# A change to a kernel

A Trainium2 kernel in raw Bass. Each change is traced through the code before it is run; then its result is given, and at the end why.

## The inputs

From the reference program:

~~~python
kernel_name = 'mk_adaln_d2_jaxref_r8_7abfa1'
~~~

The reference program's inputs, by name, type and shape:

~~~text
L0_attn_x: float32 [1, 1024, 256]
L0_attn_Wq: float32 [256, 256]
L0_attn_bq: float32 [256]
L0_attn_Wk: float32 [256, 256]
L0_attn_bk: float32 [256]
L0_attn_Wv: float32 [256, 256]
L0_attn_bv: float32 [256]
L0_attn_Wg: float32 [256, 256]
L0_attn_bg: float32 [256]
L0_attn_Wo: float32 [256, 256]
L0_attn_bo: float32 [256]
L0_ffn_gate_W_packed: int32 [2048, 128]
L0_ffn_gate_scales: float32 [2048, 8]
L0_ffn_up_W_packed: int32 [2048, 128]
L0_ffn_up_scales: float32 [2048, 8]
L0_ffn_down_W_packed: int32 [256, 1024]
L0_ffn_down_scales: float32 [256, 64]
L0_c: float32 [1, 256]
L0_wmod: float32 [256, 1536]
L1_attn_Wq: float32 [256, 256]
L1_attn_bq: float32 [256]
L1_attn_Wk: float32 [256, 256]
L1_attn_bk: float32 [256]
L1_attn_Wv: float32 [256, 256]
L1_attn_bv: float32 [256]
L1_attn_Wo: float32 [256, 256]
L1_attn_bo: float32 [256]
L1_ffn_ln1_w: float32 [256]
L1_ffn_ln2_w: float32 [256]
L1_ffn_Wq: float32 [256, 256]
L1_ffn_Wk: float32 [256, 256]
L1_ffn_Wv: float32 [256, 256]
L1_ffn_Wo: float32 [256, 256]
L1_ffn_A: float32 [256, 16]
L1_ffn_B: float32 [16, 1024]
L1_ffn_W_in_base: float32 [1024, 256]
L1_ffn_W_up_base: float32 [1024, 256]
L1_ffn_W_down: float32 [256, 1024]
L1_c: float32 [1, 256]
L1_wmod: float32 [256, 1536]
~~~

## The kernel

This version passes the check below. Parts that the changes do not touch are left out, as marked.

~~~python
from contextlib import ExitStack
import numpy as np
import concourse.bass as bass
from concourse import mybir
ALU = mybir.AluOpType
ACT = mybir.ActivationFunctionType
AX = mybir.AxisListType.X
F32 = mybir.dt.float32
F32R = mybir.dt.float32r
BF16 = mybir.dt.bfloat16
I32 = mybir.dt.int32
U16 = mybir.dt.uint16
P = 128
T = 1024
D = 256
H = 16
DH = D // H
NT = T // P
KC = D // P
HALF = 512
NH = T // HALF
CHUNK = 64
F0, F1 = 2048, 1024
FC = (F0 // P, F1 // P)
FC_BASE = (0, F0 // P)
R = 16
VW = P + 8
PARTS_ROWS = 96
NEG = -1.0e30
GROUPS = H // 4
BLOCKS = [(g, c) for c in range(NH) for g in range(GROUPS)]
def p1_banks():
    banks = []
    for blk, (g, c) in enumerate(BLOCKS):
        for ch in range(c + 1):
            for qt in range(4 * c, 4 * c + 4):
                w = min(HALF, (qt + 1) * P - ch * HALF)
                k = HALF // w
                for h0 in range(0, 4, k):
                    banks.append((blk, g, c, qt, ch, w, h0, k))
    return banks
BANKS = p1_banks()
BANKS_END = [max(i for i, x in enumerate(BANKS) if x[0] == blk) + 1 for blk in range(len(BLOCKS))]
STEPS = [(blk, g, c, kt) for blk, (g, c) in enumerate(BLOCKS) for kt in range(4 * c + 4)]
STEPS_END = [max(i for i, x in enumerate(STEPS) if x[0] == blk) + 1 for blk in range(len(BLOCKS))]
FULL = [blk for blk, (g, c) in enumerate(BLOCKS) if c == 1]
SPARE = len(STEPS) - 12
def p2_cols(c, kt):
    q0 = max(kt * P, c * HALF)
    return q0, (c + 1) * HALF - q0
def is_diag(c, kt):
    return kt // 4 == c
KV_BANK = (2, 3, 6)
RING = 3
def attention_order():
# ... lines 56 to 65 left out
    copied = 0.0
    def in_ring(what, i, cost):
        nonlocal used, pe
        b = used % RING
        pe = max(pe, freed[b]) + cost
        order.append((what, i, b, holder[b]))
        holder[b] = (what, i)
        used += 1
        return b
# ... lines 75 to 77 left out
        i, half = divmod(scores, 2)
# ... lines 79 to 87 left out
    def ready_value():
        if values == len(STEPS) or (values, 1) not in ex:
            return None
        blk, _, c, kt = STEPS[values]
        return max(ex[(values, 1)] + hop, copied if kt == 0 else 0.0)
    while values < len(STEPS) or maxima or outs:
# ... lines 94 to 99 left out
        if banks < len(BANKS):
            choice.append((ring, 2, "max"))
        t = ready_value()
        if t is not None:
# ... lines 104 to 107 left out
        now = [x for x in choice if x[0] <= pe]
        t, _, what = min(now, key=lambda x: x[1]) if now else min(choice)
        pe = max(pe, t)
        if what == "max":
            blk, g, c, qt, ch, w, h0, k = BANKS[banks]
            b = in_ring("max", banks, k * (w / 2.4 + 14 + 58 * (ch == qt // 4)))
            dve = max(dve, pe + hop) + 157 + 1.04 * k * w
            freed[b] = dve + hop
            banks += 1
            if banks == BANKS_END[blk]:
                if c == 1:
                    dve += 250
                maxima.append((dve + (1700 if blk else 200), blk))
        elif what == "rowmax":
            blk = maxima.pop(0)[1]
            b = in_ring("rowmax", blk, 80)
            act = max(act, pe + hop) + 255
            freed[b] = act + hop
            loaded[blk] = act + (3300 if blk else 4400)
        elif what == "out":
            blk = outs.pop(0)[1]
            b = in_ring("out", blk, 520)
            dve = max(dve, pe + hop) + 700
            freed[b] = dve + hop
        elif what == "score":
            i, half = divmod(scores, 2)
            blk, g, c, kt = STEPS[i]
            w = p2_cols(c, kt)[1]
            pe += 2 * (w / 2.4 + 14 + 58 * is_diag(c, kt))
            order.append(("score", i, half))
            act = max(act, pe + hop) + 160 + 1.7 * w
            ex[(i, half)] = act
            pair_free[half] = act + hop
            scores += 1
        else:
# ... lines 143 to 148 left out
            if values == STEPS_END[blk]:
                order.append(("copy", blk))
                act = max(act, pe + hop) + 590
                copied = act + hop
                outs.append((copied, blk))
    return order
ORDER = attention_order()
V_BEHIND = (1, 3, 5, 7, 9, 14, 17, 20)
def build(nc, a, out):
    ctx = ExitStack()
    with ctx:
        def sb(name, shape, dt=F32):
            return ctx.enter_context(nc.sbuf_tensor(name, shape, dt))
        def sem(name):
            return ctx.enter_context(nc.semaphore(name))
        def overlay(*groups):
            made, most, size = [], 0, {F32: 4, F32R: 4, I32: 4, BF16: 2, U16: 2}
            for group in groups:
                with ExitStack() as e:
                    made.append([e.enter_context(nc.sbuf_tensor(*x)) for x in group])
                most = max(most, sum(int(np.prod(x[1][1:])) * size[x[2]] for x in group))
            sb("hold_" + groups[0][0][0], [P, most // 4], F32)
            return made
# ... lines 172 to 208 left out
        def piece(l, n, half):
            if n < 2:
                return parts[:, n, :, half * HALF:(half + 1) * HALF]
            if half == 0:
                return early[:, n - 2, :, :]
            return late[:, n - 2, :, :] if l else parts2[:, n - 2, :, HALF:T]
# ... lines 215 to 258 left out
        psum = ctx.enter_context(nc.psum_tensor("psum", [P, 8, HALF], F32))
        bank = [psum[:, i, :] for i in range(8)]
        scr = nc.dram_tensor("parts_scratch", [4, 3, P, T], BF16, kind="Internal").ap()
        names = """ld_x ld_vec ld_wmod0 ld_wmod0b ld_raw0 ld_bias ld_rope ld_packed ld_wmod1
# ... lines 263 to 266 left out
            ln_stats ln_mv ln_ve ln_sd ln_rs ln_xn ln_t ln_f ln_hi ln_hl
            pj vj v_b g_b rp_t1 rp_t2 rp_add el_ex el_f sg
            q_t q_e kv kmd cu oc cd cr ca att_w
            att_t at_e wo_m ysem bt x_upd
            qt sp_h sp_r sp_m sp_l sp_p qr_ld0 qr_ld1 qr_ld2 qr_ld3 qr_ld4 qr_ld5 qr_ld6 qr_ld7 vp_e
            p1_s p1_mx m_max m_step m_t m_c m_ld0 m_ld1 s2 ex pv ob ot at_r
            u_t ss_ok ss_ve ss_sd ss_rs dg rb_m rb_ok a_f a_hi_s woa_m woa_ok ab
# ... lines 274 to 277 left out
        S = {n: sem(n) for n in names}
        def low_part(l, w):
            return (S["sp_l"], 2 * l + w + 1) if w < 2 else (S["sp_p"], 6 * l + w - 1)
        def split_bank(l, w):
            return w if l == 0 else w % 4
# ... lines 283 to 285 left out
            def load(dst, src, s):
                sp.dma_start(dst, src).then_inc(S[s], 16)
# ... lines 288 to 330 left out
            def parts_out(l, half, dt):
                for is_k in range(2):
                    w2 = 2 * dt + is_k
                    tok = slice(half * HALF, (half + 1) * HALF)
                    sp.wait_ge(*low_part(l, 4 * half + w2))
                    sp.dma_start(scr[w2, :, :, tok].rearrange("s p t -> p s t"), piece(l, w2, half)).then_inc(S[f"{'qk'[is_k]}w{2 * half + dt}"], 16)
            def spread(l, half, g):
                tok = slice(half * HALF, (half + 1) * HALF)
                heads = slice(4 * (g % 2), 4 * (g % 2) + 4)
                for is_k, dst in enumerate((qr, kr)):
                    sp.wait_ge(S[f"{'qk'[is_k]}w{2 * half + g // 2}"], 16 * (l + 1))
                    for first, part, n in ((0, 0, 3), (3, is_k, 2), (5, 2 * is_k, 1)):
                        src = scr[2 * (g // 2) + is_k, part:part + n].rearrange("s (d h) t -> (s d) h t", d=DH)
                        sp.dma_start(dst[DH * first:DH * (first + n), half, 4 * g:4 * g + 4, :], src[:, heads, tok]
                                     ).then_inc(S[f"qr_ld{4 * half + g}"], 16)
            def row_max(l, blk):
                n = len(BLOCKS) * l + blk
                g, c = BLOCKS[blk]
                sp.wait_ge(S["m_c"], n + 1)
                sp.dma_start(qr[PARTS_ROWS:PARTS_ROWS + 3, c, 4 * g:4 * g + 4, :].rearrange("p h t -> p (h t)"),
                             m3T[0:48, n % 2, :]).then_inc(S[f"m_ld{n % 2}"], 16)
# ... lines 352 to 385 left out
        def _(pe):
            def mm3(dst, st_hi, st_lo, mv_hi, mv_lo, first, last):
                pe.matmul(dst, st_hi, mv_hi, start=first, stop=False)
                pe.matmul(dst, st_hi, mv_lo, start=False, stop=False)
                return pe.matmul(dst, st_lo, mv_hi, start=False, stop=last)
            def layer_norm(n):
                for u in range(4):
                    half, dt = divmod(u, 2)
                    pe.wait_ge(S["ln_xn"], 8 * n + 4 * half + 4)
                    for j in range(4):
                        m = pe.transpose(bank[u][:, j * P:(j + 1) * P],
                                         xn[:, 4 * half + j, dt * P:(dt + 1) * P], ident[:, :])
                    m.then_inc(S["ln_t"], 1)
            def idle(n, b):
                for _ in range(n):
                    pe.matmul(bank[b][:, :], identb[:, :], spin[:, :], start=True, stop=True)
            def token_major(t, dst, c0, c1, b0=None):
                for kc in range(KC):
                    m = mm3(dst, h_hi[:, kc, t * P:(t + 1) * P], h_lo[:, kc, t * P:(t + 1) * P],
                            w_hi[:, kc, c0:c1], w_lo[:, kc, c0:c1], kc == 0, kc == KC - 1 and b0 is None)
                if b0 is not None:
                    if b0 == 0 and t == 0:
                        pe.wait_ge(S["spin_ok"], 1)
                        pe.wait_ge(S["bias_ok"], 48)
                    m = pe.matmul(dst, spin[0:3, 0:P], bias[:, b0:b0 + c1 - c0], start=False, stop=True)
                return m
            def attention_transposes(k):
                for u in range(4):
                    half, dt = divmod(u, 2)
                    pe.wait_ge(S["att_w"], 8 * k + (4 * half + 4 if k == 0 else 8))
                    for j in range(4):
                        m = pe.transpose(bank[(6, 7, 0, 1)[u]][:, j * P:(j + 1) * P],
                                         att[:, 4 * half + j, dt * P:(dt + 1) * P], ident[:, :])
                    m.then_inc(S["att_t"], 1)
            def out_projection(k):
                for u in range(4):
                    half, dt = divmod(u, 2)
                    pe.wait_ge(S["at_e"], 4 * k + 2 * half + 2)
                    for kc in range(KC):
                        m = pe.matmul(bank[2 + u][:, :], woT[k][:, kc, dt * P:(dt + 1) * P],
                                      attT[k][:, kc, half * HALF:(half + 1) * HALF],
                                      start=kc == 0, stop=kc == KC - 1)
                    m.then_inc(S["wo_m"], 1)
            def update(r):
                for v in range(4):
                    pe.wait_ge(S["ysem"], 4 * r + 2 * (v // 2) + 2)
                    if v >= 2:
                        pe.wait_ge(S["x_upd"], 4 * r + v - 1)
                    for j in range(2):
                        for dt in range(KC):
                            m = pe.transpose(bank[6 + v % 2][:, j * D + dt * P:j * D + (dt + 1) * P],
                                             y[:, dt, (2 * v + j) * P:(2 * v + j + 1) * P], ident[:, :])
                    m.then_inc(S["bt"], 1)
            def mlp_in(f, n):
                i, half = divmod(n, 2)
                N = 2 * FC_BASE[f] + n
# ... lines 442 to 447 left out
                for kc in range(KC):
                    w = slice(kc * P, (kc + 1) * P)
                    m = mm3(bank[4][:, :], wf_hi[:, b, w], wf_lo[:, b, w], h_hi[:, kc, tok], h_lo[:, kc, tok],
                            kc == 0, kc == KC - 1 and f == 0)
                if f == 1:
                    if i == 0:
# ... lines 454 to 464 left out
            def mlp_down(f, n):
                i, half = divmod(n, 2)
                N = 2 * FC_BASE[f] + n
                b = i % 2
                pe.wait_ge(S["it_l"], N + 1)
                for dt in range(KC):
                    w = slice(4 * P + dt * P, 4 * P + (dt + 1) * P)
                    m = mm3(bank[2 * half + dt][:, :], wf_hi[:, b, w], wf_lo[:, b, w],
                            it_hi[:, N % 2, :], it_lo[:, N % 2, :], i == 0, i == FC[f] - 1)
                m.then_inc(S["fdn"], 1)
            def mlp(f):
                units = 2 * FC[f]
                for n in range(units + 1):
                    if n < units:
                        mlp_in(f, n)
                    if n >= 1:
                        mlp_down(f, n - 1)
# ... lines 482 to 484 left out
            def modulation(wmod, l, b, j):
                for kc in range(KC):
                    m = pe.matmul(bank[b][:, j:j + 1], wmod[:, kc, j * P:(j + 1) * P], silc[:, l, kc:kc + 1],
                                  start=kc == 0, stop=kc == KC - 1)
                return m
# ... lines 490 to 497 left out
            for t in range(NT):
# ... lines 499 to 502 left out
                if t == 0:
                    pe.wait_ge(S["wt_lo"], 2)
                token_major(t, bank[4 + 2 * (t % 2)][:, :], 0, 512, 0).then_inc(S["pj"], 1)
                if t == 0:
                    pe.wait_ge(S["wt_lo"], 4)
                token_major(t, bank[5 + 2 * (t % 2)][:, :], 512, 1024, 512).then_inc(S["vj"], 1)
                if t == 4:
                    pe.wait_ge(S["ld_wmod0b"], 16)
# ... lines 511 to 514 left out
            def q_transpose(t):
                pe.wait_ge(S["el_f"], t + 1)
                if t >= 2:
                    pe.wait_ge(S["q_e"], t - 1)
                elif t == 0:
                    pe.wait_ge(S["ln_f"], 4)
                for dt in range(KC):
                    m = pe.transpose(bank[t % 2][:, dt * P:(dt + 1) * P], qk[:, t, dt * P:(dt + 1) * P], ident[:, :])
                m.then_inc(S["q_t"], 1)
            def kv_pair(t):
                pe.wait_ge(S["el_f"], t + 1)
                if t == 1:
                    pe.wait_ge(S["cu"], 1)
                elif t > 1:
                    pe.wait_ge(S["kmd"], 2 * t - 2)
                for f in range(2):
                    for r in range(2):
                        rows = slice(CHUNK * r, CHUNK * (r + 1))
                        m = pe.matmul(bank[KV_BANK[(2 * t + r) % 3]][:, f * VW:(f + 1) * VW],
                                      qk[rows, t, D + f * P:D + (f + 1) * P], v1[rows, t, f, :], start=True, stop=True)
                m.then_inc(S["kv"], 2)
            def out_pair(t):
                pe.wait_ge(S["cu"], 2 * t + 2)
                pe.wait_ge(S["q_e"], t + 1)
                if t >= 2:
                    pe.wait_ge(S["ca"], t - 1)
                for f in range(2):
                    for r in range(2):
                        c = 2 * t + r
                        rows = slice(CHUNK * r, CHUNK * (r + 1))
                        m = pe.matmul(bank[4 + t % 2][rows, f * VW:(f + 1) * VW],
                                      qT[:, f, c * CHUNK:(c + 1) * CHUNK], cum[:, c % 4, f, :], start=True, stop=True)
                m.then_inc(S["oc"], 2)
# ... lines 548 to 563 left out
                if t + 1 < NT:
                    q_transpose(t + 1)
                    kv_pair(t + 1)
                out_pair(t)
            pe.wait_ge(S["q_e"], 8)
            pe.wait_ge(S["mod_cp"], 3)
            attention_transposes(0)
            pe.wait_ge(S["ca"], 8)
            pe.wait_ge(S["wt_hi"], 5)
            out_projection(0)
            update(0)
            idle(20, 4)
            layer_norm(1)
            idle(8, 4)
            pe.wait_ge(S["ln_f"], 8)
            pe.wait_ge(S["ln_hl"], 8)
            mlp(0)
            update(1)
            pe.wait_ge(S["gl_s"], 2 * FC[0])
            idle(20, 4)
            layer_norm(2)
            pe.wait_ge(S["wt_lo"], 7)
            pe.wait_ge(S["wt_hi"], 9)
            def project(t):
                pe.wait_ge(S["ln_hl"], 8 + 2 * (t // 4) + 2)
                if t >= 2:
                    pe.wait_ge(S["rp_t2"], 8 + t - 1)
                    pe.wait_ge(S["vp_e"], t - 1)
                token_major(t, bank[4 + 2 * (t % 2)][:, :], 0, 512, 4 * D).then_inc(S["pj"], 1)
                token_major(t, bank[5 + 2 * (t % 2)][:, 0:D], 512, 768).then_inc(S["vj"], 1)
            def spread_transposes(half):
                pe.wait_ge(S["rp_add"], 8 + 4 * half + 4)
                if half:
                    pe.wait_ge(S["vp_e"], 8)
                for w in range(4 * half, 4 * half + 4):
                    dt, is_k = (w // 2) % 2, w % 2
                    for j in range(4):
                        c0 = is_k * D + dt * P
                        m = pe.transpose(bank[split_bank(0, w)][:, j * P:(j + 1) * P], qk[:, 4 * half + j, c0:c0 + P], ident[:, :])
                    m.then_inc(S["qt"], 1)
            for t in range(5):
                project(t)
            spread_transposes(0)
            for t in range(5, 8):
                project(t)
            pe.wait_ge(S["ln_f"], 12)
            idle(8, 0)
            spread_transposes(1)
            def attention(l):
                pe.wait_ge(S["sp_r"], 8 * l + (8 if l else 4))
                if l == 0:
                    pe.wait_ge(S["vp_e"], 8)
                pe.wait_ge(S["const_ok"], 1)
                def bank_free(before):
                    if before is None:
                        return
                    what, i = before
                    if what == "max":
                        pe.wait_ge(S["p1_mx"], len(BANKS) * l + i + 1)
                    elif what == "rowmax":
                        pe.wait_ge(S["m_c"], len(BLOCKS) * l + i + 1)
                    else:
                        pe.wait_ge(S["att_w"], 8 * (l + 1) + i + 1)
                if l == 0:
                    idle(4, 3)
                loaded = []
                for what, i, *at in ORDER:
                    if what == "max":
                        blk, g, c, qt, ch, w, h0, k = BANKS[i]
                        if blk not in loaded:
                            loaded.append(blk)
                            pe.wait_ge(S[f"qr_ld{4 * c + g}"], 16 * 6 * (l + 1))
                        bank_free(at[1])
                        diag = ch == qt // 4
                        for j in range(k):
                            h = 4 * g + h0 + j
                            b = bank[at[0]][:, j * w:(j + 1) * w]
                            m = pe.matmul(b, qr[0:PARTS_ROWS, c, h, (qt - 4 * c) * P:(qt - 4 * c + 1) * P],
                                          kr[0:PARTS_ROWS, ch, h, 0:w], start=True, stop=not diag)
                            if diag:
                                m = pe.matmul(b[:, w - P:w], identb[:, :], tri[:, :], start=False, stop=True)
                        m.then_inc(S["p1_s"], 1)
                        if i in V_BEHIND and l == 1:
                            t = V_BEHIND.index(i)
                            if t:
                                pe.wait_ge(S["vp_e"], 8 * l + t)
                            token_major(t, bank[3][:, 0:D], 512, 768).then_inc(S["vj"], 1)
                    elif what == "rowmax":
                        n = len(BLOCKS) * l + i
                        pe.wait_ge(S["m_step"], 4 * n + 4)
                        bank_free(at[1])
                        pe.transpose(bank[at[0]][:, :].bitcast(BF16)[0:48, 0:P],
                                     m3[:, n % 2, :, :, :].rearrange("p a b c -> p (a b c)"), identb[:, :]
                                     ).then_inc(S["m_t"], 1)
                    elif what == "score":
                        blk, gp, c, kt = STEPS[i]
                        n = 2 * (len(STEPS) * l + i) + at[0]
                        q0, w = p2_cols(c, kt)
                        if kt == 0 and at[0] == 0:
                            if blk == 0:
                                pe.wait_ge(S["kr_ones"], 4)
                                pe.wait_ge(S["sp_r"], 8 * l + 8)
                            nb = len(BLOCKS) * l + blk
                            pe.wait_ge(S[f"m_ld{nb % 2}"], 16 * (nb // 2 + 1))
                        if i >= 1:
                            pe.wait_ge(S["ex"], n - 1)
                        for j in range(2):
                            h = 4 * gp + 2 * at[0] + j
                            m = pe.matmul(bank[4 + 2 * at[0] + j][:, 0:w], kr[0:PARTS_ROWS + 3, kt // 4, h, (kt % 4) * P:(kt % 4 + 1) * P],
                                          qr[0:PARTS_ROWS + 3, c, h, q0 - c * HALF:HALF], start=True, stop=not is_diag(c, kt))
# ... lines 674 to 676 left out
                        m.then_inc(S["s2"], 1)
                    elif what == "value":
                        blk, gp, c, kt = STEPS[i]
                        n = 2 * (len(STEPS) * l + i)
                        q0, w = p2_cols(c, kt)
                        pe.wait_ge(S["ex"], n + 2)
                        if i == 0:
                            pe.wait_ge(S["vp_e"], 8 * l + 8)
                        if kt == 0 and 8 * l + blk:
                            pe.wait_ge(S["ob"], 8 * l + blk)
                        for j in range(4):
# ... lines 688 to 690 left out
                        m.then_inc(S["pv"], 2)
                    elif what == "out":
                        n = 8 * l + i
                        pe.wait_ge(S["ob"], n + 1)
# ... lines 695 to 762 left out
        def _(act):
            def weight_hi(i, dst, off):
                if i == 0:
                    act.wait_ge(S["ld_raw0"], 80)
                elif i == 5:
                    act.wait_ge(S["ld_raw1"], 64)
                    act.wait_ge(S["vj"], 8)
                elif i == 9:
                    act.wait_ge(S["ld_raw2"], 64)
                    act.wait_ge(S["qw3"], 16)
                    act.wait_ge(S["kw3"], 16)
                src = raw0[:, i] if i < 5 else raw[:, (i - 5) % 4]
                act.copy(dst[:, :, off:off + D], src).then_inc(S["wt_hi"], 1)
            def layer_norm_std(n):
                act.wait_ge(S["ln_ve"], n + 1)
                act.activation(sd[:, :], ve[:, :], ACT.Sqrt).then_inc(S["ln_sd"], 1)
            def layer_norm_mod(n):
                l, second = divmod(n, 2)
                act.wait_ge(S["mod_ok"], (1, 2, 3, 3)[n])
                for u in range(4):
                    half, dt = divmod(u, 2)
                    act.wait_ge(S["ln_t"], 4 * n + u + 1)
                    act.activation(hT[:, dt, half * HALF:(half + 1) * HALF], bank[u][:, :], ACT.Identity,
                                   scale=onep[:, l, 6 * second + 2 + dt:6 * second + 3 + dt],
                                   bias=mod[:, l, 6 * second + dt:6 * second + dt + 1]).then_inc(S["ln_f"], 1)
            def attention_out(k):
                for u in range(4):
                    half, dt = divmod(u, 2)
                    act.wait_ge(S["att_t"], 4 * k + u + 1)
                    b, dst = bank[(6, 7, 0, 1)[u]], attT[k][:, dt, half * HALF:(half + 1) * HALF]
                    if k == 1:
                        q = act.activation(dst, b[:, :], ACT.Identity, bias=vec[:, 3, dt:dt + 1])
                    else:
                        q = act.copy(dst, b[:, :])
                    q.then_inc(S["at_e"], 1)
            def projected(k):
                act.wait_ge(S["mod_ok"], k + 2)
                for u in range(4):
                    half, dt = divmod(u, 2)
                    act.wait_ge(S["wo_m"], 4 * k + u + 1)
                    act.activation(y[:, dt, half * HALF:(half + 1) * HALF], bank[2 + u][:, :], ACT.Identity,
                                   scale=gate[:, k, 4 + dt:5 + dt], bias=gbo[:, k, dt:dt + 1]).then_inc(S["ysem"], 1)
            def v_copy(l, t, src):
                act.wait_ge(S["vj"], 8 * (l + 1) + t + 1)
                if l == 0 and t == 0:
                    act.wait_ge(S["vp_ones"], 1)
                act.copy(vp[:, t, :, 0:DH], src[:, 0:D].rearrange("p (h d) -> p h d", h=H)
                         ).then_inc(S["vp_e"], 1)
            def split_hi(l, w):
                half, n = divmod(w, 4)
                act.wait_ge(S["qt"], 8 * l + w + 1)
                if l == 1 and w == 0:
                    for i in range(4):
                        act.wait_ge(S[f"qw{i}"], 16)
                        act.wait_ge(S[f"kw{i}"], 16)
                act.copy(piece(l, n, half)[:, (0, 2)[n % 2], :], bank[split_bank(l, w)][:, :]
                         ).then_inc(S["sp_h"], 1)
            def split_middle(l, w):
                act.wait_ge(S["sp_r"], 8 * l + w + 1)
                half, n = divmod(w, 4)
                act.copy(piece(l, n, half)[:, 1, :], rest[:, w % 4, :]
                         ).then_inc(S["sp_m"], 1)
            def split(l, last):
                for w in range(last + 1):
                    if w < last:
                        split_hi(l, w)
                    if w:
                        split_middle(l, w - 1)
            def mlp_operand_hi(u):
                half, dt = divmod(u, 2)
                act.wait_ge(S["h_f"], u + 1)
                act.copy(h_hi[:, dt, half * HALF:(half + 1) * HALF], t2[:, u % 2, :]).then_inc(S["h_hi_s"], 1)
            def attention(l):
                act.activation(sd[:, 0:1], minus1[:, :], ACT.Exp)
                if l == 0:
                    split_middle(0, 4)
                    split_middle(0, 5)
                for what, i, *at in ORDER:
                    if what == "score":
                        blk, gp, c, kt = STEPS[i]
                        n = 2 * (len(STEPS) * l + i) + at[0]
                        w = p2_cols(c, kt)[1]
                        if l == 1 and i == 1 and at[0] == 0:
                            act.wait_ge(S["qw3"], 32)
                            act.wait_ge(S["kw3"], 32)
                        act.wait_ge(S["s2"], n + 1)
                        if n >= 4:
                            act.wait_ge(S["pv"], n - 3)
                        b = 4 + 2 * at[0]
                        act.activation(pt[:, n % 4, :, 0:w], psum[:, b:b + 2, 0:w], ACT.Exp, scale=0.25
                                       ).then_inc(S["ex"], 1)
                        if l == 0 and at[0] == 0 and i in (20, 24, 28):
                            weight_hi(9 + (i - 20) // 4, w_hi, (i - 20) // 4 * D)
                        if l == 1 and at[0] == 1 and i - SPARE in (1, 3, 5, 7):
                            mlp_operand_hi((i - SPARE) // 2)
                    elif what == "rowmax":
                        n = len(BLOCKS) * l + i
                        act.wait_ge(S["m_t"], n + 1)
                        if n >= 2:
                            act.wait_ge(S[f"m_ld{n % 2}"], 16 * (n // 2))
                        act.copy(m3T[0:48, n % 2, :], bank[at[0]][:, :].bitcast(BF16)[0:48, 0:P]
                                 ).then_inc(S["m_c"], 1)
                        if n == 0:
                            split_middle(0, 6)
                            split_middle(0, 7)
                    elif what == "max" and i in V_BEHIND and l == 1:
                        v_copy(l, V_BEHIND.index(i), bank[3])
                    elif what == "copy":
                        n = 8 * l + i
                        act.wait_ge(S["pv"], 2 * (len(STEPS) * l + STEPS_END[i]))
                        if n >= 2:
                            act.wait_ge(S["ot"], n - 1)
                        act.copy(osb[:, n % 2, :], bank[3][:, :]).then_inc(S["ob"], 1)
            def mlp_weights_hi(f, i):
                n = FC_BASE[f] + i
                if n >= 2:
                    act.wait_ge(S["fdn"], 2 * (n - 1))
                if f == 0:
                    act.wait_ge(S["w_sc"], i + 1)
                    src = wd[:, i % 2, :].rearrange("p (m k) -> p m k", k=D)
                else:
                    act.wait_ge(S[f"nat{i}"], 48)
                    src = nat3[:, :, i * D:(i + 1) * D]
                act.copy(wf_hi[:, i % 2, :].rearrange("p (m k) -> p m k", k=D), src).then_inc(S["wf_h"], 2)
            def mlp(f, func):
                units = 2 * FC[f]
                for n in range(units + 1):
                    N = 2 * FC_BASE[f] + n
                    if n < units:
                        act.wait_ge(S["g_m"], N + 1)
                        if N >= 2:
                            act.wait_ge(S["it_s"], N - 1)
                        act.activation(gl[:, N % 2, :], bank[4][:, :], func, scale=(4.0, 1.0)[f]).then_inc(S["gl_s"], 1)
                        act.wait_ge(S["it_s"], N + 1)
                        if N >= 2:
                            act.wait_ge(S["fdn"], N - 1)
                        act.copy(it_hi[:, N % 2, :], it[:, N % 2, :]).then_inc(S["it_h"], 1)
                    if n % 2 == 0 and n // 2 + 1 < FC[f]:
                        mlp_weights_hi(f, n // 2 + 1)
            act.wait_ge(S["vec_t"], 1)
# ... lines 903 to 910 left out
            for s in range(NT + 1):
                if s < NT:
                    vg = bank[5 + 2 * (s % 2)]
                    act.wait_ge(S["vj"], s + 1)
                    act.copy(v1[:, s, :, 0:P], vg[:, 0:D].rearrange("p (f k) -> p f k", f=2)).then_inc(S["v_b"], 1)
                    act.copy(g[:, s, :], vg[:, D:2 * D]).then_inc(S["g_b"], 1)
                if s >= 1:
                    act.wait_ge(S["rp_add"], s)
                    act.activation(t2[:, (s - 1) % 2, :], qk[:, s - 1, :], ACT.Exp, bias=minus1[:, :]).then_inc(S["el_ex"], 1)
            act.wait_ge(S["g_b"], 8)
            act.activation(g[:, :, :], g[:, :, :], ACT.Sigmoid).then_inc(S["sg"], 1)
            for t in range(NT):
                if 2 <= t < 6:
                    weight_hi(t + 3, (w_hi, w_hi, w_hi, woT[1])[t - 2], (0, D, 2 * D, 0)[t - 2])
                act.wait_ge(S["q_t"], t + 1)
                act.copy(qT[:, :, t * P:(t + 1) * P], bank[t % 2][:, 0:D].rearrange("p (c k) -> p c k", c=KC)
                         ).then_inc(S["q_e"], 1)
            attention_out(0)
            projected(0)
            mlp_weights_hi(0, 0)
            layer_norm_std(1)
            layer_norm_mod(1)
            mlp(0, ACT.Gelu_apprx_tanh)
            for u in range(4):
                half, dt = divmod(u, 2)
                act.wait_ge(S["fdn"], 2 * FC[0] - 1 + half)
                act.activation(y[:, dt, half * HALF:(half + 1) * HALF], bank[u][:, :], ACT.Identity,
                               scale=gate16[:, dt:dt + 1]).then_inc(S["ysem"], 1)
            layer_norm_std(2)
            layer_norm_mod(2)
            for t in range(5):
                v_copy(0, t, bank[5 + 2 * (t % 2)])
            split(0, 4)
            for t in range(5, 8):
                v_copy(0, t, bank[5 + 2 * (t % 2)])
            for w in range(4, 8):
                split_hi(0, w)
            attention(0)
            attention_out(1)
            projected(1)
            act.wait_ge(S["woa_m"], 1)
            act.copy(woa[:, :, :], bank[1][:, 0:192].rearrange("p (c k) -> p c k", c=KC)).then_inc(S["woa_ok"], 1)
            layer_norm_std(3)
            layer_norm_mod(3)
            for t in range(NT):
                act.wait_ge(S["u_t"], t // 2 + 1)
                if t >= 2:
                    act.wait_ge(S["ss_ok"], t - 1)
                act.activation(t2[:, t % 2, 0:D], bank[4 + t // 2][:, (t % 2) * D:(t % 2 + 1) * D], ACT.Square,
                               accum_out=ss[:, t:t + 1]).then_inc(S["ss_ok"], 1)
            act.wait_ge(S["ss_ve"], 1)
            act.activation(sd[:, :], ve[:, :], ACT.Sqrt).then_inc(S["ss_sd"], 1)
            for half in range(2):
                act.wait_ge(S["rb_m"], half + 1)
                act.copy(rb[:, half * HALF:(half + 1) * HALF], bank[4 + half][:, :]).then_inc(S["rb_ok"], 1)
            for u in range(4):
                half, dt = divmod(u, 2)
                act.wait_ge(S["a_f"], u + 1)
                act.copy(h_hi[:, dt, half * HALF:(half + 1) * HALF], t2[:, u % 2, :]).then_inc(S["a_hi_s"], 1)
            split(1, 8)
            attention(1)
            attention_out(2)
# ... lines 973 to 983 left out
        def _(ve_):
            dve = ve_
            def weight_lo(i, off):
                dve.wait_ge(S["wt_hi"], i + 1)
                src = raw0[:, i] if i < 5 else raw[:, (i - 5) % 4]
                dve.tensor_tensor(w_lo[:, :, off:off + D], src, w_hi[:, :, off:off + D].bitcast(F32),
                                  ALU.subtract).then_inc(S["wt_lo"], 1)
            def layer_norm_stats(n, t0):
                for t in range(t0, t0 + 2):
                    if n == 0:
                        dve.wait_ge(S["ld_x"], 32)
                    else:
                        dve.wait_ge(S["x_upd"], 4 * (n - 1) + t // 2 + 1)
                    dve.bn_stats(stats[:, t, :], x[:, t, :]).then_inc(S["ln_stats"], 1)
                for t in range(max(t0 - 2, 0), NT if t0 == NT - 2 else t0):
                    dve.wait_ge(S["ln_stats"], 8 * n + t + 1)
                    dve.bn_aggr(mv[:, t, :], stats[:, t, :]).then_inc(S["ln_mv"], 1)
            def layer_norm(n):
                dve.wait_ge(S["ln_mv"], 8 * n + 8)
                dve.tensor_scalar(ve[:, :], mv[:, :, 1], 1e-5, None, ALU.add).then_inc(S["ln_ve"], 1)
                dve.wait_ge(S["ln_sd"], n + 1)
                dve.reciprocal(rs[:, :], sd[:, :]).then_inc(S["ln_rs"], 1)
                dve.wait_ge(S["ln_rs"], n + 1)
                for t in range(NT):
                    dst, src = xn[:, t, :], x[:, t, :]
                    if n == 1:
                        dst, src = dst.rearrange("p (c j) -> p j c", c=KC), src.rearrange("p (j c) -> p j c", c=KC)
                    dve.tensor_scalar(dst, src, mv[:, t, 0:1], rs[:, t:t + 1],
                                      ALU.subtract, ALU.mult).then_inc(S["ln_xn"], 1)
# ... lines 1013 to 1025 left out
            def modulation_copy(i, l, b, c0, c1):
                dve.wait_ge(S["mod_mm"], i + 1)
                dve.tensor_copy(mod[:, l, c0:c1], bank[b][:, c0:c1]).then_inc(S["mod_cp"], 1)
            def modulation_first():
                modulation_copy(0, 0, 5, 0, 4)
                dve.wait_ge(S["mod_cp"], 1)
                dve.tensor_scalar(onep[:, 0, 0:4], mod[:, 0, 0:4], 1.0, None, ALU.add).then_inc(S["mod_ok"], 1)
            def modulation_rest(l):
# ... lines 1034 to 1038 left out
                dve.wait_ge(S["mod_1"], 3 * l + 1)
                dve.tensor_tensor(gtmp[:, 2, l, :], gtmp[:, 1, l, :], mod[:, l, :], ALU.max).then_inc(S["mod_1"], 1)
                dve.wait_ge(S["mod_1"], 3 * l + 2)
                dve.tensor_scalar(gtmp[:, 1, l, :], gtmp[:, 2, l, :], 0.25, None, ALU.max).then_inc(S["mod_1"], 1)
                dve.wait_ge(S["mod_1"], 3 * l + 3)
                dve.scalar_tensor_tensor(gate[:, l, :], gtmp[:, 0, l, :], -1.0, gtmp[:, 1, l, :], ALU.add, ALU.mult
# ... lines 1045 to 1051 left out
            def pairs(ap, l, i):
                if l == 0:
                    return ap.rearrange("p (h j two) -> p h j two", h=2 * H, two=2)[:, :, :, i]
                return ap.rearrange("p (g two j h) -> p g two j h", g=4, two=2, h=8)[:, :, i, :, :]
            def rope_cos(l, t):
                dve.wait_ge(S["pj"], 8 * l + t + 1)
                if t >= 2:
                    dve.wait_ge(S["rp_add"], 8 * l + t - 1)
                if l == 0:
                    z = [v.rearrange("p (h d) -> p h d", d=DH) for v in (t1[:, t % 2, :], bank[4 + 2 * (t % 2)][:, :])]
                    c = rope_c[:, l, t, :].unsqueeze(1).to_broadcast([P, 2 * H, DH])
                else:
                    z = [v.rearrange("p (g d h) -> p g d h", g=4, h=8) for v in (t1[:, t % 2, :], bank[4 + 2 * (t % 2)][:, :])]
                    c = rope_c[:, l, t, :].unsqueeze(1).unsqueeze(3).to_broadcast([P, 4, DH, 8])
                dve.tensor_tensor(z[0], z[1], c, ALU.mult).then_inc(S["rp_t1"], 1)
            def rope_sin(l, t):
                if l == 0 and t >= 2:
                    dve.wait_ge(S["el_f"], t - 1)
                for i in range(2):
                    z = pairs(t2[:, t % 2, :], l, i), pairs(bank[4 + 2 * (t % 2)][:, :], l, 1 - i)
                    s = rope_s[:, l, t, :].rearrange("p (j two) -> p two j" if l == 0 else "p (two j) -> p two j", two=2)[:, i, :]
                    if l == 0:
                        s = s.unsqueeze(1).to_broadcast([P, 2 * H, DH // 2])
                    else:
                        s = s.unsqueeze(1).unsqueeze(3).to_broadcast([P, 4, DH // 2, 8])
                    q = dve.tensor_tensor(z[0], z[1], s, ALU.mult)
                q.then_inc(S["rp_t2"], 1)
            def rope_add(l, t):
                dve.wait_ge(S["rp_t1"], 8 * l + t + 1)
                dve.wait_ge(S["rp_t2"], 8 * l + t + 1)
                dve.scalar_tensor_tensor(qk[:, t, :], t1[:, t % 2, :], 1.0 - l, t2[:, t % 2, :], ALU.add, ALU.add
                                         ).then_inc(S["rp_add"], 1)
            def update(r):
                dve.wait_ge(S["ln_xn"], 8 * (r + 1))
                for v in range(4):
                    dve.wait_ge(S["bt"], 4 * r + v + 1)
                    dve.tensor_tensor(x[:, 2 * v:2 * v + 2, :], bank[6 + v % 2][:, :].rearrange("p (t d) -> p t d", t=2),
                                      x[:, 2 * v:2 * v + 2, :], ALU.add).then_inc(S["x_upd"], 1)
                    if r < 3 and v >= 1:
                        layer_norm_stats(r + 1, 2 * v - 2)
                if r < 3:
                    layer_norm_stats(r + 1, 6)
            def split(l, first=0, last=8):
                for w in range(first, last + 1):
                    if w < last:
                        half, n = divmod(w, 4)
                        dve.wait_ge(S["sp_h"], 8 * l + w + 1)
                        if w >= 4:
                            dve.wait_ge(*low_part(l, w - 4))
                        dve.tensor_tensor(rest[:, w % 4, :], bank[split_bank(l, w)][:, :],
                                          piece(l, n, half)[:, (0, 2)[n % 2], :], ALU.subtract
                                          ).then_inc(S["sp_r"], 1)
                    if first < w <= 2:
                        half, n = divmod(w - 1, 4)
                        dve.wait_ge(S["sp_m"], 8 * l + w)
                        dve.tensor_tensor(piece(l, n, half)[:, (2, 0)[n % 2], :], rest[:, (w - 1) % 4, :],
                                          piece(l, n, half)[:, 1, :], ALU.subtract).then_inc(S["sp_l"], 1)
            def scaled_product(u, w, f_sem, ok_sem, ok_base):
                half, dt = divmod(u, 2)
                tok = slice(half * HALF, (half + 1) * HALF)
                dve.wait_ge(S["rb_ok"], half + 1)
                if u >= 2:
                    dve.wait_ge(S[ok_sem], ok_base + u - 1)
                dve.scalar_tensor_tensor(t2[:, u % 2, :], hT[:, dt, tok], vec[:, w, dt:dt + 1], rb[:, tok],
                                         ALU.mult, ALU.mult).then_inc(S[f_sem], 1)
            def scaled_low(u, hi_sem, ok_sem):
                half, dt = divmod(u, 2)
                tok = slice(half * HALF, (half + 1) * HALF)
                dve.wait_ge(S[hi_sem], u + 1)
                dve.tensor_tensor(h_lo[:, dt, tok], t2[:, u % 2, :], h_hi[:, dt, tok].bitcast(F32),
                                  ALU.subtract).then_inc(S[ok_sem], 1)
# ... lines 1123 to 1136 left out
            def mlp_operands(k):
                if k == 0:
                    dve.wait_ge(S["vj"], 24)
                    low_rank_halves()
                elif k <= 8 and k % 2 == 1:
                    scaled_product(k // 2, 6, "h_f", "h_ok", 0)
                elif k <= 8:
                    scaled_low(k // 2 - 1, "h_hi_s", "h_ok")
            def attention(l):
                for what, i, *at in ORDER:
                    if what == "max":
                        n = len(BANKS) * l + i
                        blk, g, c, qt, ch, w, h0, k = BANKS[i]
                        nb = len(BLOCKS) * l + blk
                        dve.wait_ge(S["p1_s"], n + 1)
                        if i == (BANKS_END[blk - 1] if blk else 0) and nb >= 2:
                            dve.wait_ge(S["m_step"], 4 * (nb - 1))
                        dst = mx[:, nb % 2, h0:h0 + k, qt - 4, ch] if c else m16[:, nb % 2, h0:h0 + k, qt]
                        dve.tensor_reduce(dst, bank[at[0]][:, 0:k * w].rearrange("p (k w) -> p k w", k=k), AX, ALU.max
                                          ).then_inc(S["p1_mx"], 1)
                        if l == 0 and i == BANKS_END[0] - 1:
                            split(0, 4, 8)
                        if c and i == BANKS_END[blk] - 1:
                            dve.wait_ge(S["p1_mx"], n + 1)
                            dve.tensor_reduce(m16[:, nb % 2, :, :], mx[:, nb % 2, :, :, :], AX, ALU.max
                                              ).then_inc(S["m_max"], 1)
                    elif what == "score" and l == 0 and at[0] == 0 and i in (22, 26, 30):
                        weight_lo(9 + (i - 22) // 4, (i - 22) // 4 * D)
                    elif what == "score" and l == 1 and at[0] == 0 and i >= SPARE:
                        mlp_operands(i - SPARE)
                    elif what == "out":
                        gp, c = BLOCKS[i]
                        n = 8 * l + i
                        dve.wait_ge(S["ot"], n + 1)
                        if n:
                            dve.wait_ge(S["att_w"], 8 + n)
                        b = bank[at[0]][:, :].rearrange("p (t h d) -> p t h d", t=4, h=4)
                        dve.reciprocal(rd[:, :, :], b[:, :, :, DH]).then_inc(S["at_r"], 1)
                        dve.wait_ge(S["at_r"], n + 1)
                        dve.tensor_tensor(att[:, 4 * c:4 * c + 4, 4 * gp * DH:4 * (gp + 1) * DH].rearrange(
                            "p t (h d) -> p t h d", h=4), b[:, :, :, 0:DH],
                            rd[:, :, :].unsqueeze(3).to_broadcast([P, 4, 4, DH]), ALU.mult).then_inc(S["att_w"], 1)
# ... lines 1179 to 1208 left out
            def mlp_weights_lo(f, i):
                n = FC_BASE[f] + i
                if n >= 2:
                    dve.wait_ge(S["fdn"], 2 * (n - 1))
                src = wd[:, i % 2, :].rearrange("p (m k) -> p m k", k=D) if f == 0 else nat3[:, :, i * D:(i + 1) * D]
                dve.wait_ge(S["wf_h"], 2 * n + 2)
                dve.tensor_tensor(wf_lo[:, i % 2, :].rearrange("p (m k) -> p m k", k=D), src,
                                  wf_hi[:, i % 2, :].bitcast(F32).rearrange("p (m k) -> p m k", k=D),
                                  ALU.subtract).then_inc(S["wf_l"], 2)
            def mlp(f):
                units = 2 * FC[f]
                for n in range(units):
                    N = 2 * FC_BASE[f] + n
# ... lines 1222 to 1225 left out
                    dve.tensor_tensor(it[:, N % 2, :], bank[5][:, :], gl[:, N % 2, :], ALU.mult).then_inc(S["it_s"], 1)
                    if n % 2 == 0 and n // 2 + 1 < FC[f]:
                        mlp_weights_lo(f, n // 2 + 1)
                    if f == 0 and n // 2 + 2 < FC[f]:
                        (dequantise_bits, dequantise_value)[n % 2](n // 2 + 2)
            dve.memset(ones[:, :], 1.0)
# ... lines 1232 to 1243 left out
            def elu_add(t):
                dve.wait_ge(S["el_ex"], t + 1)
                dve.scalar_tensor_tensor(qk[:, t, :], t2[:, t % 2, :], 1.0, qk[:, t, :], ALU.min, ALU.max
                                         ).then_inc(S["el_f"], 1)
            for s in range(NT + 2):
# ... lines 1249 to 1254 left out
                if s < NT:
                    rope_sin(0, s)
                elif s == NT:
                    modulation_copy(1, 0, 3, 4, 12)
            def denominators(t):
                dve.wait_ge(S["oc"], 2 * t + 2)
                if t:
                    dve.wait_ge(S["cr"], t)
                b = bank[4 + t % 2][:, 0:2 * VW].rearrange("p (f e) -> p f e", f=2)
                dve.tensor_scalar(rc[:, 0, :, :], b[:, :, P:VW], 1e-6, None, ALU.add).then_inc(S["cd"], 1)
            def reciprocals(t):
                dve.wait_ge(S["cd"], t + 1)
                if t:
                    dve.wait_ge(S["ca"], t)
                dve.reciprocal(rc[:, 1, :, :], rc[:, 0, :, :]).then_inc(S["cr"], 1)
            def normalise(t):
                dve.wait_ge(S["cr"], t + 1)
                b = bank[4 + t % 2][:, 0:2 * VW].rearrange("p (f e) -> p f e", f=2)
                dve.tensor_tensor(att[:, t, :].rearrange("p (f h d) -> p f h d", f=2, h=8),
                                  b[:, :, 0:P].rearrange("p f (h d) -> p f h d", h=8),
                                  rc[:, 1, :, :].unsqueeze(3).to_broadcast([P, 2, 8, DH]), ALU.mult
                                  ).then_inc(S["ca"], 1)
            dve.wait_ge(S["const_ok"], 1)
            for c in range(16):
                dve.wait_ge(S["kv"], c + 1)
                b = bank[KV_BANK[c % 3]][:, 0:2 * VW].rearrange("p (f e) -> p f e", f=2)
                tile = (c - 3) // 2 if c >= 3 and c % 2 == 1 else None
                if tile is not None:
                    denominators(tile)
# ... lines 1284 to 1366 left out
        def _(pool):
# ... lines 1368 to 1409 left out
            def minus_ones(i):
                if i == 0:
                    pool.wait_ge(S["wf_l"], 2 * FC[0])
                pool.wait_ge(S["it_l"], 2 * FC[0] - 3 + i)
                pool.memset(kr[PARTS_ROWS:PARTS_ROWS + 3, i // 2, 8 * (i % 2):8 * (i % 2) + 8, :].bitcast(F32),
                            float(np.array([0xBF80BF80], np.uint32).view(np.float32)[0])).then_inc(S["kr_ones"], 1)
                pool.wait_ge(S["kr_ones"], i + 1)
            def mlp(f):
# ... lines 1418 to 1437 left out
                for n in range(2 * FC[f]):
                    N = 2 * FC_BASE[f] + n
# ... lines 1440 to 1449 left out
            def low_parts(l, first, last):
                for w in range(first, last):
                    half, n = divmod(w, 4)
                    pool.wait_ge(S["sp_m"], 8 * l + w + 1)
                    pool.tensor_tensor(piece(l, n, half)[:, (2, 0)[n % 2], :], rest[:, w % 4, :],
                                       piece(l, n, half)[:, 1, :], ALU.subtract).then_inc(S["sp_p"], 1)
            def attention(l):
                for blk, (g, c) in enumerate(BLOCKS):
                    n = len(BLOCKS) * l + blk
                    b = n % 2
                    if l == 0 and blk == 1:
                        low_parts(0, 4, 8)
                    if c:
                        pool.wait_ge(S["m_max"], len(FULL) * l + FULL.index(blk) + 1)
                    else:
                        pool.wait_ge(S["p1_mx"], len(BANKS) * l + BANKS_END[blk])
                    if n >= 2:
                        pool.wait_ge(S["m_t"], n - 1)
                    m = m16[:, b, :, :]
                    pool.tensor_scalar(m3[:, b, 0, :, :], m, 1.0, None, ALU.mult).then_inc(S["m_step"], 1)
                    pool.wait_ge(S["m_step"], 4 * n + 1)
                    pool.tensor_tensor(mr[:, :, :], m, m3[:, b, 0, :, :], ALU.subtract).then_inc(S["m_step"], 1)
                    pool.wait_ge(S["m_step"], 4 * n + 2)
                    pool.tensor_scalar(m3[:, b, 1, :, :], mr[:, :, :], 1.0, None, ALU.mult).then_inc(S["m_step"], 1)
                    pool.wait_ge(S["m_step"], 4 * n + 3)
                    pool.tensor_tensor(m3[:, b, 2, :, :], mr[:, :, :], m3[:, b, 1, :, :], ALU.subtract
                                       ).then_inc(S["m_step"], 1)
# ... lines 1477 to 1481 left out
def rope_tables():
    f = np.float32
    cos, sin = np.zeros((2, T, DH), f), np.zeros((2, T, DH), f)
    inv = (f(1.0) / np.power(f(10000.0), np.arange(0, DH, 2, dtype=f) / f(DH))).astype(f)
    ang = np.arange(T, dtype=f)[:, None] * inv[None, :]
    cos[0, :, 0::2] = cos[0, :, 1::2] = np.cos(ang)
    sin[0, :, 0::2], sin[0, :, 1::2] = -np.sin(ang), np.sin(ang)
    theta = np.power(f(10000.0), f(-2.0) * np.arange(DH // 2, dtype=f) / f(DH)).astype(f)
    ang = np.arange(1, T + 1, dtype=f)[:, None] * theta[None, :]
    cos[1, :, :8] = cos[1, :, 8:] = np.cos(ang)
    sin[1, :, :8], sin[1, :, 8:] = -np.sin(ang), np.sin(ang)
    return [np.ascontiguousarray(x.reshape(2, NT, P, DH).transpose(2, 0, 1, 3).reshape(P, 2 * NT * DH)) for x in (cos, sin)]
_INS = ["L0_attn_x", "L0_attn_Wq", "L0_attn_Wk", "L0_attn_Wv", "L0_attn_Wg",
# ... lines 1495 to 1499 left out
_TRANSPOSED = [f"L0_attn_W{n}" for n in "qkvgo"] + [f"L1_attn_W{n}" for n in "qkvo"]
_TRANSPOSED += [f"L1_ffn_W{n}" for n in "qkv"] + ["L1_ffn_W_down", "L0_ffn_down_W_packed", "L0_ffn_down_scales"]
def kernel(**inputs):
# ... lines 1503 to 1526 left out
    for name, arr in [*given.items(), ("rope_cos", cos), ("rope_sin", sin)]:
        arrays[f"in_{name}"] = arr
        args[name] = nc.dram_tensor(f"in_{name}", arr.shape, _mybir.dt.from_np(arr.dtype), kind="ExternalInput").ap()
    out = nc.dram_tensor("out_0", (1, T, D), _mybir.dt.float32, kind="ExternalOutput").ap()
# ... lines 1531 to 1534 left out
~~~

## The check

Each version is built for the chip and then run in the instruction-level simulator with its race detector on. The run must end, and the outputs must be finite and agree with the reference within bounds. A version can fail by a data race, a semaphore race, a deadlock, NaN or inf, wrong values, a read of memory that it has not written, or a refusal by the build. The simulator fills memory that was never written with NaN and refuses most reads of bytes that still belong to an earlier tile.

## Change 1, to the kernel above

~~~diff
--- before.py
+++ after.py
@@ -588,13 +588,9 @@
                 pe.wait_ge(S["ln_hl"], 8 + 2 * (t // 4) + 2)
                 if t >= 2:
                     pe.wait_ge(S["rp_t2"], 8 + t - 1)
-                    pe.wait_ge(S["vp_e"], t - 1)
                 token_major(t, bank[4 + 2 * (t % 2)][:, :], 0, 512, 4 * D).then_inc(S["pj"], 1)
-                token_major(t, bank[5 + 2 * (t % 2)][:, 0:D], 512, 768).then_inc(S["vj"], 1)
             def spread_transposes(half):
                 pe.wait_ge(S["rp_add"], 8 + 4 * half + 4)
-                if half:
-                    pe.wait_ge(S["vp_e"], 8)
                 for w in range(4 * half, 4 * half + 4):
                     dt, is_k = (w // 2) % 2, w % 2
                     for j in range(4):
@@ -611,8 +607,6 @@
             spread_transposes(1)
             def attention(l):
                 pe.wait_ge(S["sp_r"], 8 * l + (8 if l else 4))
-                if l == 0:
-                    pe.wait_ge(S["vp_e"], 8)
                 pe.wait_ge(S["const_ok"], 1)
                 def bank_free(before):
                     if before is None:
@@ -643,7 +637,7 @@
                             if diag:
                                 m = pe.matmul(b[:, w - P:w], identb[:, :], tri[:, :], start=False, stop=True)
                         m.then_inc(S["p1_s"], 1)
-                        if i in V_BEHIND and l == 1:
+                        if i in V_BEHIND:
                             t = V_BEHIND.index(i)
                             if t:
                                 pe.wait_ge(S["vp_e"], 8 * l + t)
@@ -865,7 +859,7 @@
                         if n == 0:
                             split_middle(0, 6)
                             split_middle(0, 7)
-                    elif what == "max" and i in V_BEHIND and l == 1:
+                    elif what == "max" and i in V_BEHIND:
                         v_copy(l, V_BEHIND.index(i), bank[3])
                     elif what == "copy":
                         n = 8 * l + i
@@ -938,11 +932,7 @@
                                scale=gate16[:, dt:dt + 1]).then_inc(S["ysem"], 1)
             layer_norm_std(2)
             layer_norm_mod(2)
-            for t in range(5):
-                v_copy(0, t, bank[5 + 2 * (t % 2)])
             split(0, 4)
-            for t in range(5, 8):
-                v_copy(0, t, bank[5 + 2 * (t % 2)])
             for w in range(4, 8):
                 split_hi(0, w)
             attention(0)
~~~

### Trace

1. The diff, hunk by hunk.
   - Tensor `project(t)`: drops `wait_ge(vp_e, t - 1)` and the V product into banks 5/7, columns 0:256, with its `vj` increment.
   - Tensor `spread_transposes(1)`: drops `wait_ge(vp_e, 8)`.
   - Tensor `attention(0)`: drops `wait_ge(vp_e, 8)` at entry.
   - Tensor "max" branch: the V product into `bank[3][:, 0:D]` now runs for l = 0 as well, with `vp_e` waits and `vj` increments.
   - Scalar "max" branch: `v_copy(l, ..., bank[3])` now runs for l = 0.
   - Scalar main sequence: the eight `v_copy(0, t, ...)` calls around `split(0, 4)` are removed.
   The definitions of `h_hi`, `w_hi`, `vp` and the overlays, and part of the Vector main sequence, are left out.

2. Does `project` lose protection for its Q/K banks? It writes banks 4 and 6 by `4 + 2 * (t % 2)`. Bank 4 at t = 2 was read by `rope_cos(1, 0)` and `rope_sin(1, 0)`. `pe.wait_ge(S["rp_t2"], 8 + t - 1)` is 9 at t = 2, and covers the second reader. The sine op follows the cosine op in Vector's FIFO as far as the printed functions show; the interleaving of the calls is left out. The removed `vp_e` wait guarded only banks 5/7, which `project` no longer writes.

3. Do the transposes of half 1 need the removed wait? `split_bank(0, w)` returns w, so w = 4..7 writes banks 4..7. Banks 4 and 6 were read by rope, and `rp_add` at 8 + 4 + 4 = 16 follows both `rp_t1` and `rp_t2` for every tile. Banks 5 and 7 no longer receive V. Bank 7's previous printed use was `update(1)`, whose reads precede the `x_upd` counts that feed the later layer norm. Bank 5 was read for `it_s`, which comes before the MLP's down products. That question closes.

4. Is bank 3 free for V at l = 0? The entry wait is `sp_r >= 4`. The w = 3 subtraction reads `bank[split_bank(0, 3)]`, bank 3, and increments `sp_r` to 4 after waiting `sp_h` for the Scalar read. `idle(4, 3)` then writes bank 3 from the same engine, and matmuls complete in order. The score ring uses banks 0..2 (`RING = 3`). The first "value" step waits `vp_e >= 8`, after all V copies. The bank is free.

5. Semaphore totals. `vj` has 8 from layer 0 of the first part. `v_copy(0, t)` waits 8 + t + 1, thus 9..16, and the eight moved products bring `vj` to 16. l = 1 brings 24, which matches `wait_ge(vj, 24)`. `vp_e` reaches 8, then 16. Totals agree with the constants.

6. Are the V weights still intact? Scalar's `weight_hi(11, w_hi, 512)` fires at score i = 28. Its queue meets the "max" 20 copy first, because value step 0 waits `vp_e >= 8` and score n waits `pv` at n - 3, so late scores cannot precede value 0 in a working order. Each copy waits for its product by `vj`. This also closes.

7. Now the interleaving at the start of `attention(0)`. The number of maxima in block 0 is needed. BLOCKS[0] is (g 0, c 0), ch = 0, qt = 0..3. The widths are 128, 256, 384, 512, and k = 512 // w gives 4, 2, 1, 1. Banks per qt: 1, 2, 4, 4, total 11. So `BANKS_END[0]` = 11, and maxima 0..10 belong to block 0. `V_BEHIND = (1, 3, 5, 7, 9, ...)` places five V products before max 10.

8. Tensor trace in `attention(0)`.
   - max 0, max 1, then V with t = 0: `if t:` is false, so there is no wait. `vj` becomes 9.
   - max 2, max 3, then V with t = 1: `pe.wait_ge(S["vp_e"], 8 * l + t)` is `vp_e >= 1`.
   Max 4 through 10 follow in the same instruction stream.

9. Who raises `vp_e` to 1? Only `v_copy` increments it, and the Scalar engine runs it. The earlier calls are gone, so the first one is in the ORDER loop at max 1. Before that loop Scalar executes, for l = 0:
   `split_middle(0, 4)`
   `split_middle(0, 5)`
   The first begins with `act.wait_ge(S["sp_r"], 8 * l + w + 1)`, that is `sp_r >= 5`.

10. Who raises `sp_r` to 5? The increment is in Vector's `split`, at `w < last`. The w = 4 pass at l = 0 is issued by:
   `if l == 0 and i == BANKS_END[0] - 1:`
   `split(0, 4, 8)`
   This sits after the reduction of max 10. Could an omitted Vector line do w = 4 earlier? The printed call performs w = 4..7 and must bring the count from 4 to 8. A second pass would push `sp_r` past 8 before l = 1, whose waits `8 * l + w + 1` start at 9. The Tensor entry wait of 4 fits an earlier pass over w = 0..3 only. So 5 comes from this call.

11. Vector at max 10 waits `dve.wait_ge(S["p1_s"], n + 1)`, thus `p1_s >= 11`. Tensor has incremented `p1_s` four times (max 0..3) when it reaches `vp_e >= 1`. Vector handles maxima 0..3 and then stops at `p1_s >= 5`.

12. The cycle: Tensor waits for `vp_e` 1 from Scalar; Scalar waits for `sp_r` 5 from Vector; Vector waits for `p1_s` 5 from Tensor. Could ORDER change it? Maxima are emitted by increasing index, so max 3 precedes max 10 whatever scores lie between. Scalar's two splits precede its whole loop. Pool's `low_parts(0, 4, 8)` comes after block 0's maxima and increments only `sp_p`, so it cannot break the ring.

13. Why l = 1 is free of this: there Scalar runs `split(1, 8)` before `attention(1)`, with no `split_middle` inside, and Vector's mid-loop split is limited to `l == 0`. Its V products meet copies without a pending `sp_r`.

14. Weighing. Banks, totals and weight lifetime close on printed lines. The three-engine wait cycle does not depend on timing; it holds on every schedule at the second V product of `attention(0)`. The forecast is a hang there, before any output is written.

Verdict before the run: it deadlocks (chance of passing: 2 in 100).

### Result

The version deadlocked.

~~~text
DeadlockException: Deadlock detected!
simulate(): machine quiescent with 61 timeline(s) still parked — deadlock:
  core 0 I-157: parked on SemWait { wait: SyncWait { sync_type: semaphore, id: 190, ant_name: Some("m_c"), wait_mode: sem_ge_imm, wait_value: Some(1), wait_reg: None }, receive_overhead_ns: 0 }
  core 0 I-1722: parked on SemWait { wait: SyncWait { sync_type: semaphore, id: 184, ant_name: Some("vp_e"), wait_mode: sem_ge_imm, wait_value: Some(1), wait_reg: None }, receive_overhead_ns: 29 }
~~~

## Trying a fix

Steps 9 to 12 found this fault: I-1722 is parked on `vp_e` 1, and I-157 on `m_c` 1 follows from it; the other parked timelines are cut. The repair lets the first five copies run before Scalar waits for `sp_r` 5, since that count follows max 10.

~~~diff
--- before.py
+++ after.py
@@ -829,7 +829,4 @@
             def attention(l):
                 act.activation(sd[:, 0:1], minus1[:, :], ACT.Exp)
-                if l == 0:
-                    split_middle(0, 4)
-                    split_middle(0, 5)
                 for what, i, *at in ORDER:
                     if what == "score":
@@ -860,4 +857,7 @@
                             split_middle(0, 6)
                             split_middle(0, 7)
+                    elif what == "max" and l == 0 and i == BANKS_END[0] - 1:
+                        split_middle(0, 4)
+                        split_middle(0, 5)
                     elif what == "max" and i in V_BEHIND:
                         v_copy(l, V_BEHIND.index(i), bank[3])
~~~

Scalar now meets the copies at max 1, 3, 5, 7 and 9 first, then the middle splits at max 10, where Vector issues `split(0, 4, 8)`. Index 10 is not in `V_BEHIND`, and `sp_m` still counts 5, 6, 7, 8 in order. Row maximum 0 needs only `p1_mx` 11, so Pool's block 0 adds no cycle. The remaining risk is in left-out lines: an overlay on `h_hi`, `w_hi` or `vp`, or another wait for the V products. Chance of passing: 66 in 100.

The patched version passed the check.

The run confirms that `attention(0)` completes once the five copies precede the two middle splits; the patched version was not run on a chip. The patch cures the fault and keeps the moved V products. It gives up nothing of the change: Scalar takes up the two splits at max 10, whose reduction `split(0, 4, 8)` follows on Vector, so their `sp_r` counts could not come before it.

## Why change 1 failed

The rule comes from the code's semaphore counts: a wait that stands before a loop must not need an increment that depends on work inside the same engine's loop. `split_middle(0, 4)` and `split_middle(0, 5)` stand before the loop in the original kernel too. There the eight `v_copy(0, ...)` calls came before `attention(0)`, and no l = 0 wait on `vp_e` lay between the maxima of block 0. A chip would hang too: the Trainium skill on debugging hangs lists unsatisfiable semaphore waits as a cause. Not run.

The trace in hindsight. The forecast was right. Steps 8 to 12 decided it, and their counts hold: 11 banks in block 0, and Tensor stopping after four maxima. Step 10 inferred from totals that no left-out Vector line raises `sp_r` to 5; the deadlock and the repair, which moves only the two splits, support that inference. Step 2 rested on left-out interleaving of the rope calls. Step 4 names the ring wrongly: banks 0..2 serve the "max", "rowmax" and "out" entries, while "score" writes `bank[4 + 2 * at[0] + j]`, banks 4..7; neither touches bank 3. The patched version keeps the moved V products, so the simulator accepts the bank 3 use and weight lifetime of steps 4 and 6; that does not settle the chip.

To carry over. When a producer or consumer is moved into a shared issue-order loop, list the waits that each engine meets ahead of the moved work, those before the loop included, and check that none needs an increment that depends, through any chain of waits, on work that the same engine issues later.
